# A change to a kernel

A Trainium2 kernel in raw Bass. Each change is traced through the code before it is run; then its result is given, and at the end why.

## The inputs

The reference program's inputs, by name, type and shape:

~~~text
x: float32 [32, 56, 256]
ctx_2048: float32 [32, 1500, 256]
L0_attn_Wq: float32 [256, 256]
L0_attn_Wk: float32 [16, 256]
L0_attn_Wv: float32 [16, 256]
L0_attn_Wo: float32 [256, 256]
L0_ffn_gate_w: float32 [8, 256]
L0_ffn_w1: float32 [704, 256]
L0_ffn_w3: float32 [704, 256]
L0_ffn_w2: float32 [256, 704]
L0_ffn_a1: float32 [8, 16, 256]
L0_ffn_b1: float32 [8, 704, 16]
L0_ffn_a3: float32 [8, 16, 256]
L0_ffn_b3: float32 [8, 704, 16]
L0_ffn_a2: float32 [8, 16, 704]
L0_ffn_b2: float32 [8, 256, 16]
~~~

## The kernel

This version passes the check below. Parts that the changes do not touch are left out, as marked.

~~~python
import numpy as np
import concourse.bass as bass
from concourse import mybir
from contextlib import ExitStack
F32 = mybir.dt.float32
F32R = mybir.dt.float32r
I32 = mybir.dt.int32
ALU = mybir.AluOpType
ACT = mybir.ActivationFunctionType
AX = mybir.AxisListType
B, T, D = 32, 56, 256
H, DH = 16, 16
SK = 1500
F, E, R = 704, 8, 16
# ... lines 15 to 17 left out
P = 128
KD = D // P
HB = H // KD
GR = B // 2
SLOT = 64
NCH = 4
CB = B // NCH
CT = CB * T
CG = CB // 2
KT = 125
# ... lines 28 to 32 left out
PR = 2 * T
TAIL = T - 1
NF = -(-F // P)
# ... lines 36 to 80 left out
def self_attention(nc, a):
    with ExitStack() as ctx:
        def sb(name, shape, dt=F32):
            return ctx.enter_context(nc.sbuf_tensor(name, shape, dt))
        def sem(name):
            return ctx.enter_context(nc.semaphore(name))
        cst, X, X1T = a["cst"], a["X"], a["X1T"]
        ps = a["ps"]
        def C(name, rows=P):
            lo, hi = CONST[name]
            return cst[0:rows, lo:hi]
        xT = sb("xT", [P, KD, B * T])
# ... lines 93 to 120 left out
        s_c, s_x, s_xt, s_w = sem("c_loaded"), sem("x_loaded"), sem("xT_loaded"), sem("wqk_loaded")
# ... lines 122 to 124 left out
        with nc.Block() as block:
# ... lines 126 to 140 left out
            def _(pe):
# ... lines 142 to 144 left out
                for c in range(NCH):
                    for t in range(3):
                        if c >= 2:
                            pe.wait_ge(s_cp, (c - 2) * 3 + t + 1)
                        for k in range(KD):
                            w = wqr[:, k, t * P:(t + 1) * P] if t < 2 else wk[:, k, :]
                            last = nc.tensor.matmul(ps[:, (c % 2) * 3 + t, 0:CT], w, xT[:, k, c * CT:(c + 1) * CT],
# ... lines 152 to 154 left out
            def _(dve):
# ... lines 156 to 159 left out
                for v, (dst, tab) in enumerate(((m1, "cos"), (m2, "sin"))):
                    nc.vector.tensor_tensor(dst[:], wq[:, :, v, :], C(tab).unsqueeze(1).to_broadcast([P, KD, D]),
                                            ALU.mult).then_inc(s_rot, 1)
# ... lines 163 to 165 left out
            def _(act):
                for c in range(NCH):
                    for t in range(3):
                        act.wait_ge(s_prj, c * 3 + t + 1)
                        dst = qT[:, t, c * CT:(c + 1) * CT] if t < 2 else kT[:, 0, c * CT:(c + 1) * CT]
                        nc.scalar.activation(dst, ps[:, (c % 2) * 3 + t, 0:CT], ACT.Copy).then_inc(s_cp, 1)
# ... lines 172 to 182 left out
        s_pv, s_at, s_y = sem("attended"), sem("at_ready"), sem("projected_out")
        s_ya, s_bn, s_ag, s_va, s_pw = sem("y1_ready"), sem("bn1"), sem("ag1"), sem("va1s"), sem("rstd1")
        s_xn, s_xst, s_xr, s_x1t = sem("xn1_ready"), sem("x1_stored"), sem("x1_turned"), sem("x1T_ready")
        with nc.Block() as block:
            @block.gpsimd
            def _(pool):
                def stage(i, par):
# ... lines 190 to 195 left out
                    for b in range(2):
                        nc.gpsimd.tensor_tensor(
                            kbd[:, par, b, :, :],
                            kT[:, 0:1, bass.ds(g * PR + b * T, T)].to_broadcast([P, HB, T]),
                            C("head").unsqueeze(2).to_broadcast([P, HB, T]), ALU.mult).then_inc(s_kb, 1)
                def finish(i, par):
                    g = i * 2 + par
                    pool.wait_ge(s_rd, g + 1)
                    nc.gpsimd.tensor_tensor(pn[:, par, :, 0:T], pe_[:, par, :, :],
                                            rden[:, par, :].unsqueeze(2).to_broadcast([P, H, T]),
                                            ALU.mult).then_inc(s_pn, 1)
# ... lines 207 to 221 left out
            def _(pe):
                def scores(i, par):
# ... lines 224 to 226 left out
                    for k in range(KD):
                        for b in range(2):
                            last = nc.tensor.matmul(ps[SLOT * b:SLOT * (b + 1), 2 * par + k, 0:HB * T],
                                                    qs[:, par, k, b, :], kbd[:, par, b, :, :].rearrange("p h n -> p (h n)"),
                                                    start=True, stop=True)
                    last.then_inc(s_s1, 1)
                    pe.wait_ge(s_wo, 32)
                    pe.wait_ge(s_vs, g)
                    for b in range(2):
                        for hp in range(2):
                            for k in range(KD):
                                last = nc.tensor.matmul(
                                    ps[SLOT * hp:SLOT * (hp + 1), 6, 256 + 32 * b:256 + 32 * (b + 1)],
                                    xs[:, par, k, b, :], wv[:, k, hp, :], start=(k == 0), stop=(k == KD - 1),
                                    skip_group_check=True)
                    last.then_inc(s_v, 1)
                def rest(i, par):
                    g = i * 2 + par
                    pe.wait_ge(s_pn, g + 1)
                    for hp in range(NP):
                        last = nc.tensor.transpose(ps[:, 4 + hp // 4, (hp % 4) * P:(hp % 4 + 1) * P],
                                                   pn[:, par, 2 * hp:2 * hp + 2, :].rearrange("p h n -> p (h n)"),
                                                   C("ident"))
                        if hp % 4 == 3:
                            last.then_inc(s_t1, 1)
                    pe.wait_ge(s_vs, g + 1)
                    pe.wait_ge(s_pt, (g + 1) * 2)
                    for hp in range(NP):
                        for b in range(2):
                            q = 32 * (hp % 4)
                            o = (hp // 4) * P + b * SLOT
                            last = nc.tensor.matmul(ps[q:q + 32, 6, o:o + SLOT], vs[:, par, b, :],
                                                    pts[:, hp, b * SLOT:(b + 1) * SLOT], start=True, stop=True,
                                                    skip_group_check=True)
                    last.then_inc(s_pv, 1)
                    pe.wait_ge(s_at, g + 1)
                    pe.wait_ge(s_x1t, g * KD)
                    for k in range(KD):
                        last = nc.tensor.matmul(ps[:, 7, 0:D], at[:, k, :], wo[:, k, :], start=(k == 0),
                                                stop=(k == KD - 1))
                    last.then_inc(s_y, 1)
                    pe.wait_ge(s_xn, g + 1)
                    for k in range(KD):
                        last = nc.tensor.transpose(ps[:, 7, D + k * P:D + (k + 1) * P], xn[:, k * P:(k + 1) * P],
                                                   C("ident"))
                    last.then_inc(s_xr, 1)
# ... lines 273 to 285 left out
            def _(dve):
                def soft(i, par):
# ... lines 288 to 297 left out
                    nc.vector.reduce_max(mx[:], sm[:], AX.X).then_inc(s_mx, 1)
                    dve.wait_ge(s_mx, g + 1)
                    nc.vector.tensor_tensor(sm[:], sm[:], mx[:].unsqueeze(2).to_broadcast([P, H, T]),
                                            ALU.subtract).then_inc(s_sb, 1)
                    dve.wait_ge(s_ex, g + 1)
                    nc.vector.reduce_sum(den[:, par, :], pe_[:, par, :, :], AX.X).then_inc(s_dn, 1)
                    dve.wait_ge(s_dn, g + 1)
                    nc.vector.reciprocal(rden[:, par, :], den[:, par, :]).then_inc(s_rd, 1)
                def norm(i, par):
                    g = i * 2 + par
                    dve.wait_ge(s_y, g + 1)
# ... lines 309 to 319 left out
                    dve.wait_ge(s_xr, g)
                    nc.vector.tensor_scalar(xn[:], y[:], mv[:, 0:1], rs[:, 0:1], ALU.subtract,
                                            ALU.mult).then_inc(s_xn, 1)
# ... lines 323 to 335 left out
            def _(act):
                def soft(i, par):
# ... lines 338 to 341 left out
                    nc.scalar.activation(vs[:, par, :, :].rearrange("p b n -> p (b n)"), ps[:, 6, 256:320],
                                         ACT.Copy).then_inc(s_vs, 1)
                def rest(i, par):
                    g = i * 2 + par
                    for j in range(2):
# ... lines 347 to 349 left out
                        nc.scalar.activation(pts[:, 4 * j:4 * j + 4, :].rearrange("p a n -> p (a n)"), ps[:, 4 + j, :],
                                             ACT.Copy).then_inc(s_pt, 1)
                    act.wait_ge(s_pv, g + 1)
                    act.wait_ge(s_y, g)
                    nc.scalar.activation(at[:].rearrange("p a n -> p (a n)"), ps[:, 6, 0:256],
                                         ACT.Copy).then_inc(s_at, 1)
                    act.wait_ge(s_xn, g + 1)
                    nc.scalar.activation(X[:, bass.ds(g, 1), :].rearrange("p a d -> p (a d)"), xn[:],
                                         ACT.Copy).then_inc(s_xst, 1)
                    act.wait_ge(s_xr, g + 1)
                    for k in range(KD):
                        last = nc.scalar.activation(
# ... lines 362 to 364 left out
                        last.then_inc(s_x1t, 1)
# ... lines 366 to 382 left out
def cross_attention(nc, a):
    with ExitStack() as ctx:
        def sb(name, shape, dt=F32):
            return ctx.enter_context(nc.sbuf_tensor(name, shape, dt))
        def sem(name):
            return ctx.enter_context(nc.semaphore(name))
        cst, X, X1T, ps = a["cst"], a["X"], a["X1T"], a["ps"]
        def C(name, rows=P):
# ... lines 391 to 428 left out
        s_rd, s_y0, s_y, s_bn, s_ag = sem("rden2_ready"), sem("y0_ready"), sem("y2_ready"), sem("bn2"), sem("ag2")
# ... lines 430 to 432 left out
        TB, O = 6, 7
        with nc.Block() as block:
            @block.sync
            def _(sp):
# ... lines 437 to 442 left out
                def place_queries(n, par, scored):
# ... lines 444 to 446 left out
                    for h in range(2):
                        for to in range(2):
                            rows, other = slice(64 * h, 64 * h + 64), slice(64 * to, 64 * to + 64)
# ... lines 450 to 457 left out
                def place_keys(n, par, last):
                    for k in range(KD):
                        sp.wait_ge(s_kl, n * KD + k + 1)
                        for h in range(2):
                            rows, other = slice(64 * h, 64 * h + 64), slice(64 * (1 - h), 64 * (1 - h) + 64)
                            sp.dma_start(kq[rows, par, 2 * k + h, :].bitcast(F32),
                                         kh[rows, k, :].bitcast(F32)).then_inc(s_kd[k], 16)
                            sp.dma_start(kq[other, par, 2 * k + h, :].bitcast(F32),
                                         cT[rows, k, :]).then_inc(s_kd[k], 16)
# ... lines 467 to 488 left out
            def _(pool):
# ... lines 490 to 492 left out
                def queries(n, placed):
                    if placed is not None:
                        pool.wait_ge(*placed)
                    for k in range(KD):
                        nc.gpsimd.tensor_tensor(
                            qbd[:, k, :, :], X1T[:, k:k + 1, bass.ds(n * T, T)].to_broadcast([P, HB, T]),
                            C("head4").unsqueeze(2).to_broadcast([P, HB, T]), ALU.mult).then_inc(s_q, 1)
                    pool.wait_ge(s_q, (n + 1) * KD)
                    nc.gpsimd.tensor_tensor(qh[:].rearrange("p k h n -> p (k h n)"),
                                            qbd[:].rearrange("p k h n -> p (k h n)"),
                                            zero[:].to_broadcast([P, KD * HB * T]), ALU.add).then_inc(s_qh, 1)
                    pool.wait_ge(s_qh, n + 1)
                    nc.gpsimd.tensor_tensor(qbd[:], qbd[:], qh[:].bitcast(F32), ALU.subtract).then_inc(s_ql, 1)
                def keys(n):
                    for k in range(KD):
# ... lines 508 to 511 left out
                        nc.gpsimd.tensor_tensor(cT[:, k, :], cT[:, k, :], kh[:, k, :].bitcast(F32),
                                                ALU.subtract).then_inc(s_kl, 1)
# ... lines 514 to 533 left out
            def _(pe):
                def scores(i, j, u):
# ... lines 536 to 545 left out
                    for part in range(2):
                        last = nc.tensor.matmul(
# ... lines 548 to 550 left out
                    last.then_inc(s_s, 1)
                def turn(i, j, u):
                    pe.wait_ge(s_ex, i * (STEPS * NU) + j * NU + u + 1)
                    n = j * NU + u - 1
                    if n >= 0:
                        e = COPIER[(n // NU) % 2][n % NU]
                        pe.wait_ge(s_cp[e], i * per[e] + copies(e, n // NU, n % NU))
                    elif not (isinstance(i, int) and i == 0):
                        e = COPIER[1][NU - 1]
                        pe.wait_ge(s_cp[e], i * per[e])
                    for t in range(TU):
                        last = nc.tensor.transpose(ps[0:KT, TB, t * PR:(t + 1) * PR],
                                                   pr[:, j % 2, u * UN + t * KT:u * UN + (t + 1) * KT],
                                                   cst[0:PR, 0:PR])
                    last.then_inc(s_t, 1)
                def values(i, half, piece):
# ... lines 567 to 575 left out
                    for qp in range(2):
                        c = (2 * g2 + qp) * 64
                        last = nc.tensor.matmul(ps[64 * qp:64 * (qp + 1), O, g2 * 2 * PR:(g2 + 1) * 2 * PR],
# ... lines 579 to 582 left out
                    if piece == NT - 1:
                        last.then_inc(s_pv, 1)
                def finish(i):
# ... lines 586 to 592 left out
                    for k in range(KD):
                        last = nc.tensor.transpose(ps[:, TB, k * P:(k + 1) * P],
                                                   aT[:, k, :, :].rearrange("p b n -> p (b n)"), C("ident"))
                    last.then_inc(s_at, 1)
                def body(i, first, last_body):
                    for j in range(STEPS):
# ... lines 599 to 605 left out
                        if j == 5 and not first:
# ... lines 607 to 610 left out
                        turn(i, j, 0)
# ... lines 612 to 614 left out
                        turn(i, j, 1)
                        piece(0)
                        piece(1)
                        turn(i, j, 2)
# ... lines 619 to 622 left out
                with pe.Fori(1, GR - 1) as i:
# ... lines 624 to 635 left out
            def _(dve):
                def maximum(i, j, u):
# ... lines 638 to 643 left out
                    nc.vector.reduce_max(mx[:, j % 2, u:u + 1], ps[0:PR, bank, 0:free], AX.X).then_inc(s_mx, 1)
                    if u == NU - 1:
# ... lines 646 to 648 left out
                        nc.vector.reduce_max(mx[:, j % 2, NU:NU + 1], ps[0:PR, bank, UN - TAIL:UN],
                                             AX.X).then_inc(s_mx, 1)
                        dve.wait_ge(s_mx, (n + 1) * (NU + 1))
                        nc.vector.tensor_reduce(nmx[:, j % 2:j % 2 + 1], mx[:, j % 2, :], AX.X, ALU.max,
                                                negate=True).then_inc(s_nmx, 1)
                def evacuate(i, par):
                    n = i * 2 + par
                    dve.wait_ge(s_pv, (n + 1) * 2)
                    nc.vector.tensor_tensor(om[:].rearrange("p a h n -> p (a h) n"),
                                            ps[:, O, 0:KD * 4 * T].rearrange("p (a n) -> p a n", n=T),
                                            cst_own.unsqueeze(2).to_broadcast([P, KD * 4, T]),
                                            ALU.mult).then_inc(s_om, 1)
# ... lines 661 to 663 left out
                    nc.vector.reduce_sum(aT[:, :, par, 0:T], om[:].rearrange("p a h n -> p a n h"),
                                         AX.X).then_inc(s_aT, 1)
                    dve.wait_ge(s_ex, (n + 1) * NP * NU)
                    nc.vector.reduce_sum(ssum[:, par, :], sums[:, par, :, :], AX.X).then_inc(s_ss, 1)
                def norm(i):
# ... lines 669 to 672 left out
                    nc.vector.tensor_tensor(y[:].rearrange("p (h d) -> p h d", d=DH),
                                            ps[:, TB, 0:D].rearrange("p (h d) -> p h d", d=DH),
                                            rden[:].unsqueeze(2).to_broadcast([P, H, DH]), ALU.mult).then_inc(s_y0, 1)
                def norm_stats(i):
                    dve.wait_ge(s_y0, i + 1)
                    nc.vector.tensor_tensor(y[:], y[:], X[:, bass.ds(i, 1), :].rearrange("p a d -> p (a d)"),
                                            ALU.add).then_inc(s_y, 1)
                    dve.wait_ge(s_y, i + 1)
# ... lines 681 to 686 left out
                def norm_apply(i):
                    dve.wait_ge(s_pw, i + 1)
                    nc.vector.tensor_scalar(X[:, bass.ds(i, 1), :].rearrange("p a d -> p (a d)"), y[:], mv[:, 0:1],
                                            rs[:, 0:1], ALU.subtract, ALU.mult).then_inc(s_x2, 1)
# ... lines 691 to 694 left out
                def body(i, first, last_body):
                    for j in range(STEPS):
                        if j == 4 and not first:
# ... lines 698 to 700 left out
                        if j == 5 and not first:
# ... lines 702 to 707 left out
                                copy_unit(i, j, u, dve, nc.vector.tensor_copy, "D")
                        if j == 5 and not first:
                            norm_stats(i - 1)
                        if j == 11 and not first:
# ... lines 712 to 715 left out
                with dve.Fori(1, GR - 1) as i:
# ... lines 717 to 723 left out
            def _(act):
                def emit(dst, src):
                    return nc.scalar.activation(dst, src, ACT.Copy)
# ... lines 727 to 746 left out
                with act.Fori(1, GR - 1) as i:
                    body(i, False)
                body(GR - 1, True)
def feed_forward(nc, a):
    RAW = 2
    RING = 8
    assert (NF - 2) * CT >= 2 * FP and 3 * D >= FP
    with ExitStack() as ctx:
        def sb(name, shape, dt=F32):
            return ctx.enter_context(nc.sbuf_tensor(name, shape, dt))
        def sem(name):
            return ctx.enter_context(nc.semaphore(name))
        cst, X, ps = a["cst"], a["X"], a["ps"]
        def C(name, rows=P):
            lo, hi = CONST[name]
            return cst[0:rows, lo:hi]
        w13 = sb("w13", [P, 2, KD, FP])
        a13 = sb("a13", [P, 2, KD, E * R])
        step13 = sb("step13", [P, 2, E, FP], F32R)
        raw = sb("step_raw", [P, 2, FP])
        stack = sb("stack", [P, E, 2, P], F32R)
# ... lines 768 to 770 left out
        gate = sb("gate", [P, KD, E])
        xc = sb("xc", [P, CG, D])
        xT = sb("x2T", [P, KD, CG, 2, SLOT])
        lg = sb("logits", [P, CG, E])
        l2 = sb("logits2", [P, CG, E])
        eq = sb("eq", [P, CG, E])
        cand = sb("cand", [P, CG, E])
        oh = [sb(f"first{n}", [P, CG, E]) for n in range(2)]
        top = [sb(f"top{n}", [P, CG]) for n in range(2)]
# ... lines 780 to 790 left out
        we = sb("we", [P, E, CT])
        uh = sb("u_high", [P, 2, CT], F32R)
        ul = sb("u_low", [P, 2, CT], F32R)
        um = sb("u_stacked", [P, 2, E, CT], F32R)
        si = sb("silu", [P, 2, CT])
        pg = sb("gated", [P, 3, CT])
        wt = sb("weighted", [P, RING, CT])
        acc = sb("acc", [P, NF, CT])
        u2 = raw[:, :, 0:CT]
        raws = [raw[:], acc[:].rearrange("p f n -> p (f n)")[:, 2 * CT:2 * CT + 2 * FP]
# ... lines 801 to 810 left out
        s_w0, s_w, s_low = sem("first_weights_loaded"), sem("weights_loaded"), sem("low_ready")
        s_bw = [sem(f"factors_loaded{n}") for n in range(RAW)]
        s_sk = sem("stack_ready")
        s_hi, s_stp = sem("step_high_ready"), sem("steps_ready")
        s_xc, s_xr, s_xT = sem("xc_ready"), sem("x2_turned"), sem("x2T_ready")
        s_lp, s_lg, s_r, s_e = sem("logits_done"), sem("logits_out"), sem("router"), sem("router_exp")
        s_wt, s_wT, s_bd = sem("weights_turned"), sem("wT_ready"), sem("wbd_ready")
        s_wp, s_we = sem("we_done"), sem("we_ready")
        s_up, s_uh, s_ul = sem("u_done"), sem("u_high_ready"), sem("u_low_ready")
        s_sp, s_um = sem("u_picked"), sem("u_stacked_ready")
        s_h, s_si, s_pg, s_wg, s_ac, s_u2 = (sem("hidden"), sem("silu_ready"), sem("gated_ready"),
                                             sem("weighted_ready"), sem("acc_ready"), sem("u2_done"))
        s_u2s = sem("u2_out")
        s_o, s_y, s_bn, s_ag, s_va, s_pw, s_ob = (sem("out_done"), sem("y3_ready"), sem("bn3"), sem("ag3"),
                                                  sem("va3_ready"), sem("rstd3_ready"), sem("ob_ready"))
        s_st = [sem("stored0"), sem("stored1")]
        NR = 20
        FE = [(f, e) for f0 in range(0, NF, 2) for e in range(E) for f in (f0, f0 + 1)]
        NFE = len(FE)
        LAG = 2
# ... lines 831 to 836 stand in the diff
            return c * NF * (E - 1) + sum(e > 0 for _, e in FE[:n + 1])
        with nc.Block() as block:
            @block.sync
            def _(sp):
                for dst, src in (
                        (gate[:], a["gateT"].rearrange("(k p) n -> p k n", p=P)),
                        (a13[:], a["a13T"].rearrange("v (k p) n -> p v k n", p=P)),
                        (acc[:].rearrange("p f n -> p (f n)")[:, 0:E * 2 * P], a["stack"].rearrange("p e v n -> p (e v n)"))):
                    sp.dma_start(dst, src).then_inc(s_w0, 16)
                sp.dma_start(w13[:], a["w13T"].rearrange("v (k p) n -> p v k n", p=P)).then_inc(s_w, 16)
                for e in range(RAW):
                    if e == 1:
                        sp.wait_ge(s_sk, 1)
                    sp.dma_start(raws[e], a["b13T"][:, :, e, :]).then_inc(s_bw[e], 16)
                for dst, src in (
                        (a2[:], a["a2T"].rearrange("(k p) e n -> p k e n", p=P)),
                        (b2[:], a["b2T"].rearrange("b p n -> p b n")),
                        (w2[:], a["w2T"].rearrange("(k p) n -> p k n", p=P))):
                    sp.dma_start(dst, src).then_inc(s_w, 16)
                for e in range(RAW, E):
                    sp.wait_ge(s_stp, 2 * (e - RAW + 1))
                    sp.dma_start(raws[e % RAW], a["b13T"][:, :, e, :]).then_inc(s_bw[e % RAW], 16)
                ov = a["out"].rearrange("(g two) t d -> two t g d", two=2)
                def chunk(c):
                    for gg in range(CG):
                        sp.wait_ge(s_ob, c * CG + gg + 1)
                        for par in range(2):
                            sp.dma_start(ov[par, :, bass.ds(c * CG + gg, 1), :].rearrange("t a d -> t (a d)"),
                                         ob[SLOT * par:SLOT * par + T, gg % 2, :]).then_inc(s_st[gg % 2], 16)
                chunk(0)
                with sp.Fori(1, NCH) as c:
                    chunk(c)
                for n in range(2):
                    sp.wait_ge(s_st[n], GR * 16)
# ... lines 871 to 880 stand in the diff
                            nc.gpsimd.tensor_tensor(acc[0:w, f, :], wt[0:w, (n - 2) % RING, :], wt[0:w, n % RING, :],
                                                    ALU.add).then_inc(s_ac, 1)
                        elif e > 1:
                            pool.wait_ge(s_ac, sums_done(c, n - 2))
                            nc.gpsimd.tensor_tensor(acc[0:w, f, :], acc[0:w, f, :], wt[0:w, n % RING, :],
                                                    ALU.add).then_inc(s_ac, 1)
# ... lines 887 to 931 stand in the diff
                    pe.wait_ge(s_bd, c + 1)
# ... lines 933 to 948 stand in the diff
                    def down(b):
                        n = 8 * (b // 2) + b % 2
                        pe.wait_ge(s_wg, c * NFE + n + 7)
                        for q in range(4):
                            f, e = FE[n + 2 * q]
                            last = nc.tensor.matmul(ps[32 * q:32 * q + 32, U2B + e // 4, 0:CT], a2[:, f, e, :],
                                                    wt[:, (n + 2 * q) % RING, :], start=(f == 0),
                                                    stop=(f == NF - 1), skip_group_check=True)
                        last.then_inc(s_u2, 1)
                    for n, (f, e) in enumerate(FE):
                        if n >= 2:
                            pe.wait_ge(s_si, c * NFE + n - 1)
                            pe.wait_ge(s_pg, c * NFE + n - 1)
                        if first and f == 0:
                            pe.wait_ge(s_stp, 2 * (e + 1))
                        if e == 0 and f not in EARLY:
                            for v in range(2):
                                for k in range(KD):
                                    base(f, v, k)
                        for v in range(2):
                            last = nc.tensor.matmul(ps[:, hb(f) + v, 0:CT], step13[:, v, e, f * P:(f + 1) * P],
                                                    um[:, v, e, :], start=False, stop=True, skip_group_check=True)
                        last.then_inc(s_h, 1)
                        if f % 2 == 0 and f + 2 in EARLY and 2 <= e < 2 + 2 * KD:
# ... lines 973 to 980 stand in the diff
                        for f in range(NF + 2):
                            for par in range(2):
                                cols = slice((2 * gg + par) * T, (2 * gg + par + 1) * T)
                                o = ps[SLOT * par:SLOT * par + T, OB + gg // 2, (gg % 2) * D:(gg % 2 + 1) * D]
                                last = nc.tensor.matmul(o, acc[:, f, cols] if f < NF else u2[:, f - NF, cols],
                                                        w2[:, f, :] if f < NF else b2[:, f - NF, :],
# ... lines 987 to 1021 stand in the diff
                        if n >= 2:
# ... lines 1023 to 1035 stand in the diff
                nc.vector.memset(ps[:, OB:OB + 2, :], 0.0).then_inc(s_low, 1)
                nc.vector.memset(wbd[:], 0.0).then_inc(s_low, 1)
                dve.wait_ge(s_low, 3)
                def factors(e):
                    dve.wait_ge(s_bw[e % RAW], 16 * (e // RAW + 1))
                    for v in range(2):
                        n = e * 2 + v
                        if n:
                            dve.wait_ge(s_stp, n)
                        nc.vector.tensor_scalar(high, raws[e % RAW][:, v, :], C("sign_low"), None,
                                                ALU.mult).then_inc(s_hi, 1)
                        dve.wait_ge(s_hi, n + 1)
# ... lines 1048 to 1083 stand in the diff
                        link(v.tensor_reduce(idx[:], cand[:], AX.X, ALU.min))
                        link(v.tensor_tensor(oh[n][:], cand[:], idx[:].unsqueeze(2).to_broadcast(wide), ALU.is_equal))
# ... lines 1086 to 1092 stand in the diff
                    link(v.tensor_tensor(r2[:], tt[:], r1[:], ALU.mult))
                    link(v.tensor_tensor(wB[:], oh[1][:], r2[:].unsqueeze(2).to_broadcast(wide), ALU.mult))
                    link(v.tensor_tensor(wr[:], wA[:], wB[:], ALU.add))
                    assert count[0] == NR, count[0]
                    dve.wait_ge(s_wT, c + 1)
                    v.tensor_tensor(
                        wbd[0:CG * E],
                        wT[:].rearrange("p (b n) -> p b n", n=SLOT)[:, :, 0:T].unsqueeze(1)
# ... lines 1101 to 1106 stand in the diff
                    dve.wait_ge(s_we, (c + 1) * E)
                    for n, (f, e) in enumerate(FE):
                        w = FT[f][1]
                        if first and f == 0 and e + 2 < E:
                            factors(e + 2)
                        if n >= 3:
                            dve.wait_ge(s_wg, c * NFE + n - 2)
                        dve.wait_ge(s_si, c * NFE + n + 1)
                        v.tensor_tensor(pg[:, n % 3, :], si[:, n % 2, :], ps[:, hb(f) + 1, 0:CT],
# ... lines 1116 to 1128 stand in the diff
                        dve.wait_ge(s_low, 2)
                        dve.wait_ge(s_bn, g + 1)
                        v.bn_aggr(mv[:], st[:]).then_inc(s_ag, 1)
                        dve.wait_ge(s_ag, g + 1)
                        v.tensor_scalar_add(va[:], mv[:, 1:2], EPS).then_inc(s_va, 1)
                        dve.wait_ge(s_pw, g + 1)
                        if gg >= 2:
                            dve.wait_ge(s_st[gg % 2], (c * 2 + gg // 2) * 32)
                        else:
# ... lines 1138 to 1146 stand in the diff
        a["X"] = ctx.enter_context(nc.sbuf_tensor("X", [P, GR, D], F32))
        a["ps"] = ctx.enter_context(nc.psum_tensor("ps", [P, 8, 512], F32))
        with nc.sbuf_tensor("X1T", [P, KD, B * T], F32) as X1T:
            a["X1T"] = X1T
            self_attention(nc, a)
            if upto >= 2:
                cross_attention(nc, a)
        if upto >= 3:
            feed_forward(nc, a)
        else:
            with nc.semaphore("dbg") as s, nc.Block() as block:
                @block.sync
                def _(sp):
                    ov = a["out"].rearrange("(g two) t d -> two t g d", two=2)
                    for par in range(2):
                        sp.dma_start(ov[par], a["X"][SLOT * par:SLOT * par + T, :, :]).then_inc(s, 16)
                    sp.wait_ge(s, 32)
def layouts(i):
# ... lines 1165 to 1168 left out
    def wide(m):
# ... lines 1170 to 1175 left out
    for v, n in enumerate(("L0_ffn_b1", "L0_ffn_b3")):
        rows = i[n].transpose(2, 0, 1)
        b13[:, 1, :, v, :, 0:F] = rows
        b13[:, 0, :, v, 1:, 0:F] = rows[:, :-1]
    b13 = b13.reshape(P, 2, E, FP)
    stack = np.zeros((E, R, E, 2, 2, 2, 2, R), np.float32)
    for e in range(E):
        for m in range(2):
            if e - 1 + m >= 0:
                for part in range(2):
                    for n in range(2):
                        stack[e - 1 + m, range(R), e, part, n, part, m, range(R)] = 1.0
    stack = stack.reshape(P, E, 2, P)
    return {
        "consts": constants(),
        "x": i["x"], "xT": t(i["x"].reshape(B * T, D).T),
        "ctx": i["ctx_2048"], "ctxT": t(i["ctx_2048"].transpose(0, 2, 1)),
        "wqT": t(np.stack([wq.T, wq[swap].T], 1)),
        "wkT": t(np.tile(wk, (HB, 1)).T),
        "wvT": t(np.stack([np.concatenate([wv.T, z], 1), np.concatenate([z, wv.T], 1)], 1)),
        "woT": t(i["L0_attn_Wo"].T),
        "gateT": t(i["L0_ffn_gate_w"].T),
        "w13T": wide(np.stack([i["L0_ffn_w1"].T, i["L0_ffn_w3"].T])),
        "a13T": t(np.stack([i["L0_ffn_a1"].reshape(E * R, D).T, i["L0_ffn_a3"].reshape(E * R, D).T])),
        "b13T": b13, "stack": stack,
        "a2T": a2, "b2T": b2.reshape(2, P, D), "w2T": wide(i["L0_ffn_w2"]).T.copy(),
# ... lines 1202 to 1213 left out
~~~

## The check

Each version is built for the chip and then run in the instruction-level simulator with its race detector on. The run must end, and the outputs must be finite and agree with the reference within bounds. A version can fail by a data race, a semaphore race, a deadlock, NaN or inf, wrong values, a read of memory that it has not written, or a refusal by the build. The simulator fills memory that was never written with NaN and refuses most reads of bytes that still belong to an earlier tile.

## Change 1, to the kernel above

~~~diff
--- before.py
+++ after.py
@@ -831,6 +831,11 @@
         NDN = NFE // 4
         U2B, OB = 4, 6
         EARLY = (2, 4)
+        TURN = NFE - 15
+        LOGITS = {TURN + 1: (0, 1), TURN + 2: (2, 3)}
+        UP = {TURN + 3 + n: n for n in range(4)}
+        SPLIT = TURN + 7
+        PICK = {TURN + 8 + n: (n,) for n in range(5)} | {NFE - 2: (5, 6), NFE - 1: (7,)}
         def hb(f):
             return (0, 2, OB)[f % 3]
         def sums_done(c, n):
@@ -871,10 +876,13 @@
             @block.gpsimd
             def _(pool):
                 pool.wait_ge(s_low, 3)
-                def chunk(c):
-                    pool.wait_ge(s_y, c * CG)
+                def copy_rows(c):
                     nc.gpsimd.tensor_copy(xc[:], X[:, bass.ds(c * CG, CG), :]).then_inc(s_xc, 1)
+                def chunk(c, last_chunk):
                     for n, (f, e) in enumerate(FE):
+                        if n == NFE // 3 and not last_chunk:
+                            pool.wait_ge(s_xr, c + 1)
+                            copy_rows(c + 1)
                         w = FT[f][1]
                         pool.wait_ge(s_wg, c * NFE + n + 1)
                         if e == 1:
@@ -887,45 +895,52 @@
                     for gg in range(CG):
                         pool.wait_ge(s_va, c * CG + gg + 1)
                         nc.gpsimd.tensor_tensor(rs[:], va[:], mh[:], ALU.pow).then_inc(s_pw, 1)
-                chunk(0)
-                with pool.Fori(1, NCH) as c:
-                    chunk(c)
+                copy_rows(0)
+                chunk(0, False)
+                with pool.Fori(1, NCH - 1) as c:
+                    chunk(c, False)
+                chunk(NCH - 1, True)
             @block.tensor
             def _(pe):
                 pe.wait_ge(s_w0, 16 * 3)
-                def chunk(c, first):
+                def turn(c):
                     pe.wait_ge(s_xc, c + 1)
                     for gg in range(CG):
                         for k in range(KD):
                             last = nc.tensor.transpose(ps[:, k, gg * P:(gg + 1) * P],
                                                        xc[:, gg, k * P:(k + 1) * P], C("ident"))
                     last.then_inc(s_xr, 1)
-                    pe.wait_ge(s_xT, (c + 1) * KD)
-                    for gg in range(CG):
-                        for k in range(KD):
-                            last = nc.tensor.matmul(ps[:, 2, gg * E:(gg + 1) * E],
-                                                    xT[:, k, gg, :, :].rearrange("p b n -> p (b n)"),
-                                                    gate[:, k, :], start=(k == 0), stop=(k == KD - 1),
-                                                    skip_group_check=True)
-                    last.then_inc(s_lp, 1)
+                def logits(c, gg):
+                    if gg == 0:
+                        pe.wait_ge(s_xT, (c + 1) * KD)
+                    for k in range(KD):
+                        last = nc.tensor.matmul(ps[:, 0, gg * E:(gg + 1) * E],
+                                                xT[:, k, gg, :, :].rearrange("p b n -> p (b n)"),
+                                                gate[:, k, :], start=(k == 0), stop=(k == KD - 1),
+                                                skip_group_check=True)
+                    if gg == CG - 1:
+                        last.then_inc(s_lp, 1)
+                def up(c, n):
+                    v, k = n // KD, n % KD
+                    last = nc.tensor.matmul(ps[:, 1 - v, v * SLOT:v * SLOT + CT], a13[:, v, k, :],
+                                            xT[:, k, :, :, 0:T], start=(k == 0), stop=(k == KD - 1),
+                                            skip_group_check=True)
+                    if n == 2 * KD - 1:
+                        last.then_inc(s_up, 1)
+                def pick(c, e, first=False):
+                    if e == 0:
+                        if first:
+                            pe.wait_ge(s_sk, 1)
+                        pe.wait_ge(s_ul, (c + 1) * 2)
                     for v in range(2):
-                        for k in range(KD):
-                            last = nc.tensor.matmul(ps[:, v, 0:CT], a13[:, v, k, :], xT[:, k, :, :, 0:T],
-                                                    start=(k == 0), stop=(k == KD - 1))
-                    last.then_inc(s_up, 1)
-                    if first:
-                        pe.wait_ge(s_sk, 1)
-                    pe.wait_ge(s_uh, (c + 1) * 2)
-                    pe.wait_ge(s_ul, (c + 1) * 2)
-                    for e in range(E):
-                        for v in range(2):
-                            n = e * 2 + v
-                            if n >= 4:
-                                pe.wait_ge(s_um, c * 2 * E + n - 3)
-                            nc.tensor.matmul(ps[:, 4 + n % 4, 0:CT], stack[:, e, 0, :], uh[:, v, :], start=True,
-                                             stop=False)
-                            nc.tensor.matmul(ps[:, 4 + n % 4, 0:CT], stack[:, e, 1, :], ul[:, v, :], start=False,
-                                             stop=True).then_inc(s_sp, 1)
+                        n = e * 2 + v
+                        if n >= 2:
+                            pe.wait_ge(s_um, c * 2 * E + n - 1)
+                        nc.tensor.matmul(ps[:, v, 0:CT], stack[:, e, 0, :], uh[:, v, :], start=True, stop=False)
+                        nc.tensor.matmul(ps[:, v, 0:CT], stack[:, e, 1, :], ul[:, v, :], start=False,
+                                         stop=True).then_inc(s_sp, 1)
+                def weights(c):
+                    pe.wait_ge(s_um, (c + 1) * 2 * E)
                     pe.wait_ge(s_r, (c + 1) * NR)
                     nc.tensor.transpose(ps[0:CG * E, 3, 0:P], wr[:].rearrange("p g e -> p (g e)"),
                                         C("ident")).then_inc(s_wt, 1)
@@ -933,16 +948,22 @@
                     for e in range(E):
                         if e >= 4:
                             pe.wait_ge(s_we, c * E + e - 3)
-                        else:
-                            pe.wait_ge(s_um, (c + 1) * 2 * E - 3 + e)
                         lo = CONST["expert"][0] + e
-                        nc.tensor.matmul(ps[:, 4 + e % 4, 0:CT],
+                        nc.tensor.matmul(ps[:, e % 4, 0:CT],
                                          cst[:, lo:lo + 1].to_broadcast([P, P]),
                                          wbd[:].rearrange("p g b n -> p (g b n)"), start=True,
                                          stop=True).then_inc(s_wp, 1)
+                turn(0)
+                for gg in range(CG):
+                    logits(0, gg)
+                for n in range(2 * KD):
+                    up(0, n)
+                for e in range(E):
+                    pick(0, e, True)
+                weights(0)
+                pe.wait_ge(s_w, 16 * 4)
+                def chunk(c, first, last_chunk):
                     pe.wait_ge(s_we, (c + 1) * E)
-                    if first:
-                        pe.wait_ge(s_w, 16 * 4)
                     def base(f, v, k):
                         nc.tensor.matmul(ps[:, hb(f) + v, 0:CT], w13[:, v, k, f * P:(f + 1) * P],
                                          xT[:, k, :, :, 0:T], start=(k == 0), stop=False, skip_group_check=True)
@@ -973,8 +994,21 @@
                             base(f + 2, (e - 2) // KD, (e - 2) % KD)
                         if n > 8 and n % 8 in (1, 2):
                             down((n // 8 - 1) * 2 + n % 8 - 1)
+                        if not last_chunk:
+                            if n == TURN:
+                                turn(c + 1)
+                            for gg in LOGITS.get(n, ()):
+                                logits(c + 1, gg)
+                            if n in UP:
+                                up(c + 1, UP[n])
+                            for expert in PICK.get(n, ()):
+                                pick(c + 1, expert)
                     for b in range(NDN - 2, NDN):
                         down(b)
+                    if not last_chunk:
+                        pe.wait_ge(s_si, (c + 1) * NFE)
+                        pe.wait_ge(s_pg, (c + 1) * NFE)
+                        weights(c + 1)
                     pe.wait_ge(s_ac, sums_done(c, NFE - 1))
                     pe.wait_ge(s_u2s, (c + 1) * 2)
                     for gg in range(CG):
@@ -987,35 +1021,46 @@
                                                         start=(f == 0), stop=(f == NF + 1), skip_group_check=True)
                         if gg % 2:
                             last.then_inc(s_o, 1)
-                chunk(0, True)
-                with pe.Fori(1, NCH) as c:
-                    chunk(c, False)
+                chunk(0, True, False)
+                with pe.Fori(1, NCH - 1) as c:
+                    chunk(c, False, False)
+                chunk(NCH - 1, False, True)
             @block.scalar
             def _(act):
                 act.wait_ge(s_w0, 16 * 3)
                 nc.scalar.activation(stack[:].rearrange("p e v n -> p (e v n)"),
                                      acc[:].rearrange("p f n -> p (f n)")[:, 0:E * 2 * P],
                                      ACT.Copy).then_inc(s_sk, 1)
-                def chunk(c):
+                def rows(c):
                     act.wait_ge(s_xr, c + 1)
                     for k in range(KD):
                         nc.scalar.activation(xT[:, k, :, :, :].rearrange("p g b n -> p (g b n)"), ps[:, k, :],
                                              ACT.Copy).then_inc(s_xT, 1)
+                def high_parts(c):
                     act.wait_ge(s_up, c + 1)
                     for v in range(2):
-                        nc.scalar.activation(uh[:, v, :], ps[:, v, 0:CT], ACT.Copy, scale=2.0).then_inc(s_uh, 1)
-                    for e in range(E):
-                        for v in range(2):
-                            n = e * 2 + v
-                            act.wait_ge(s_sp, c * 2 * E + n + 1)
-                            nc.scalar.activation(um[:, v, e, :], ps[:, 4 + n % 4, 0:CT], ACT.Copy).then_inc(s_um, 1)
+                        nc.scalar.activation(uh[:, v, :], ps[:, 1 - v, v * SLOT:v * SLOT + CT], ACT.Copy,
+                                             scale=2.0).then_inc(s_uh, 1)
+                def picked(c, e):
+                    for v in range(2):
+                        act.wait_ge(s_sp, c * 2 * E + e * 2 + v + 1)
+                        nc.scalar.activation(um[:, v, e, :], ps[:, v, 0:CT], ACT.Copy).then_inc(s_um, 1)
+                def exponential(c):
                     act.wait_ge(s_r, c * NR + 10)
                     nc.scalar.activation(tt[:], dif[:], ACT.Exp).then_inc(s_e, 1)
+                def weights(c):
                     act.wait_ge(s_wt, c + 1)
                     nc.scalar.activation(wT[:], ps[0:CG * E, 3, 0:P], ACT.Copy).then_inc(s_wT, 1)
                     for e in range(E):
                         act.wait_ge(s_wp, c * E + e + 1)
-                        nc.scalar.activation(we[:, e, :], ps[:, 4 + e % 4, 0:CT], ACT.Copy).then_inc(s_we, 1)
+                        nc.scalar.activation(we[:, e, :], ps[:, e % 4, 0:CT], ACT.Copy).then_inc(s_we, 1)
+                rows(0)
+                high_parts(0)
+                for e in range(E):
+                    picked(0, e)
+                exponential(0)
+                weights(0)
+                def chunk(c, last_chunk):
                     for n, (f, e) in enumerate(FE):
                         w = FT[f][1]
                         act.wait_ge(s_h, c * NFE + n + 1)
@@ -1023,13 +1068,26 @@
                             act.wait_ge(s_pg, c * NFE + n - 1)
                         nc.scalar.activation(si[0:w, n % 2, :], ps[0:w, hb(f), 0:CT],
                                              ACT.Silu).then_inc(s_si, 1)
+                        if not last_chunk:
+                            if n == TURN:
+                                rows(c + 1)
+                            if n == SPLIT:
+                                high_parts(c + 1)
+                            for expert in PICK.get(n, ()):
+                                picked(c + 1, expert)
+                    if not last_chunk:
+                        exponential(c + 1)
                     act.wait_ge(s_u2, (c + 1) * NDN)
                     for h in range(2):
                         nc.scalar.activation(u2[:, h, :], ps[:, U2B + h, 0:CT], ACT.Copy,
                                              scale=2.0).then_inc(s_u2s, 1)
-                chunk(0)
-                with act.Fori(1, NCH) as c:
-                    chunk(c)
+                    if not last_chunk:
+                        act.wait_ge(s_wg, (c + 1) * NFE)
+                        weights(c + 1)
+                chunk(0, False)
+                with act.Fori(1, NCH - 1) as c:
+                    chunk(c, False)
+                chunk(NCH - 1, True)
             @block.vector
             def _(dve):
                 nc.vector.memset(mh[:], -0.5).then_inc(s_low, 1)
@@ -1048,36 +1106,25 @@
                         nc.vector.scalar_tensor_tensor(out=step13[:, v, e, :], in0=raws[e % RAW][:, v, :],
                                                        scalar=C("sign"), in1=high.bitcast(F32), op0=ALU.mult,
                                                        op1=ALU.subtract).then_inc(s_stp, 1)
-                def chunk(c, first):
-                    count = [0]
+                v = nc.vector
+                wide = [P, CG, E]
+                def chain(c, done):
+                    count = [done]
                     def link(ins):
                         count[0] += 1
                         ins.then_inc(s_r, 1)
                         dve.wait_ge(s_r, c * NR + count[0])
-                    v = nc.vector
-                    wide = [P, CG, E]
-                    def weigh(n):
-                        dve.wait_ge(s_pg, c * NFE + n + 1)
-                        if n >= RING:
-                            m = n - RING
-                            dve.wait_ge(s_ac, sums_done(c, m + (2 if FE[m][1] == 0 else 0)))
-                            dve.wait_ge(s_u2, c * NDN + m // 8 * 2 + m % 2 + 1)
-                        v.tensor_tensor(wt[:, n % RING, :], pg[:, n % 3, :], we[:, FE[n][1], :],
-                                        ALU.mult).then_inc(s_wg, 1)
+                    return link, count
+                def choose(c):
                     dve.wait_ge(s_lp, c + 1)
-                    link(v.tensor_copy(lg[:].rearrange("p g e -> p (g e)"), ps[:, 2, 0:CG * E]))
-                    for n in range(2):
-                        dve.wait_ge(s_uh, c * 2 + n + 1)
-                        v.scalar_tensor_tensor(out=ul[:, n, :], in0=ps[:, n, 0:CT], scalar=2.0,
-                                               in1=uh[:, n, :].bitcast(F32), op0=ALU.mult,
-                                               op1=ALU.subtract).then_inc(s_ul, 1)
+                    link, count = chain(c, 0)
+                    link(v.tensor_copy(lg[:].rearrange("p g e -> p (g e)"), ps[:, 0, 0:CG * E]))
                     link(v.tensor_copy(l2[:], lg[:]))
                     for n in range(2):
-                        src = l2
-                        link(v.reduce_max(top[n][:], src[:], AX.X))
+                        link(v.reduce_max(top[n][:], l2[:], AX.X))
                         if n == 1:
                             link(v.tensor_tensor(dif[:], top[1][:], top[0][:], ALU.subtract))
-                        link(v.tensor_tensor(eq[:], src[:], top[n][:].unsqueeze(2).to_broadcast(wide), ALU.is_equal))
+                        link(v.tensor_tensor(eq[:], l2[:], top[n][:].unsqueeze(2).to_broadcast(wide), ALU.is_equal))
                         link(v.scalar_tensor_tensor(out=cand[:], in0=eq[:], scalar=-float(E),
                                                     in1=C("iota").unsqueeze(1).to_broadcast(wide), op0=ALU.mult,
                                                     op1=ALU.add))
@@ -1086,7 +1133,16 @@
                         if n == 0:
                             link(v.scalar_tensor_tensor(out=l2[:], in0=oh[0][:], scalar=-3.0e38, in1=lg[:],
                                                         op0=ALU.mult, op1=ALU.add))
+                    assert count[0] == NR - 6, count[0]
+                def low_parts(c):
+                    for n in range(2):
+                        dve.wait_ge(s_uh, c * 2 + n + 1)
+                        v.scalar_tensor_tensor(out=ul[:, n, :], in0=ps[:, 1 - n, n * SLOT:n * SLOT + CT], scalar=2.0,
+                                               in1=uh[:, n, :].bitcast(F32), op0=ALU.mult,
+                                               op1=ALU.subtract).then_inc(s_ul, 1)
+                def weights(c):
                     dve.wait_ge(s_e, c + 1)
+                    link, count = chain(c, NR - 6)
                     link(v.tensor_scalar_add(t1[:], tt[:], 1.0))
                     link(v.reciprocal(r1[:], t1[:]))
                     link(v.tensor_tensor(wA[:], oh[0][:], r1[:].unsqueeze(2).to_broadcast(wide), ALU.mult))
@@ -1101,6 +1157,18 @@
                         .to_broadcast([CG * E, CG, 2, T]),
                         C("grp", CG * E).unsqueeze(2).unsqueeze(3).to_broadcast([CG * E, CG, 2, T]),
                         ALU.mult).then_inc(s_bd, 1)
+                choose(0)
+                low_parts(0)
+                weights(0)
+                def chunk(c, first, last_chunk):
+                    def weigh(n):
+                        dve.wait_ge(s_pg, c * NFE + n + 1)
+                        if n >= RING:
+                            m = n - RING
+                            dve.wait_ge(s_ac, sums_done(c, m + (2 if FE[m][1] == 0 else 0)))
+                            dve.wait_ge(s_u2, c * NDN + m // 8 * 2 + m % 2 + 1)
+                        v.tensor_tensor(wt[:, n % RING, :], pg[:, n % 3, :], we[:, FE[n][1], :],
+                                        ALU.mult).then_inc(s_wg, 1)
                     if first:
                         factors(0)
                         factors(1)
@@ -1116,13 +1184,20 @@
                                         ALU.mult).then_inc(s_pg, 1)
                         if n > 0:
                             weigh(n - 1)
+                        if not last_chunk:
+                            if n == TURN + 4:
+                                choose(c + 1)
+                            if n == SPLIT:
+                                low_parts(c + 1)
                     weigh(NFE - 1)
+                    if not last_chunk:
+                        weights(c + 1)
                     for gg in range(CG):
                         g = c * CG + gg
                         if gg % 2 == 0:
                             dve.wait_ge(s_o, c * 2 + gg // 2 + 1)
                         dve.wait_ge(s_ob, g)
-                        v.tensor_tensor(y, ps[:, OB + gg // 2, (gg % 2) * D:(gg % 2 + 1) * D], xc[:, gg, :],
+                        v.tensor_tensor(y, ps[:, OB + gg // 2, (gg % 2) * D:(gg % 2 + 1) * D], X[:, bass.ds(g, 1), :].rearrange("p a d -> p (a d)"),
                                         ALU.add).then_inc(s_y, 1)
                         dve.wait_ge(s_y, g + 1)
                         v.bn_stats(st[:], y).then_inc(s_bn, 1)
@@ -1138,9 +1213,10 @@
                             dve.wait_ge(s_st[gg % 2], c * 64)
                         v.tensor_scalar(ob[:, gg % 2, :], y, mv[:, 0:1], rs[:, 0:1], ALU.subtract,
                                         ALU.mult).then_inc(s_ob, 1)
-                chunk(0, True)
-                with dve.Fori(1, NCH) as c:
-                    chunk(c, False)
+                chunk(0, True, False)
+                with dve.Fori(1, NCH - 1) as c:
+                    chunk(c, False, False)
+                chunk(NCH - 1, False, True)
 def program(nc, a, upto=3):
     with ExitStack() as ctx:
         a["cst"] = ctx.enter_context(nc.sbuf_tensor("cst", [P, CW], F32))
~~~

### Trace

**1. Hunks.**
- a. New TURN, LOGITS, UP, SPLIT, PICK.
- b. Pool: `copy_rows(c + 1)` writes `xc` at `n == NFE // 3` after `s_xr`; the `s_y` wait goes.
- c. Pool loop peeled. PE front part split into `turn` (banks 0,1), `logits` (bank 2 to 0), `up` (bank `1 - v`, column `v * SLOT`), `pick` (banks 4-7 to 0,1; `s_uh` wait dropped), `weights` (new `s_um` wait).
- d. Expert weights go from banks 4-7 to 0-3; prologue for chunk 0.
- e. PE runs the front part of chunk c+1 inside the FE loop, and `weights(c + 1)` after `down`.
- f. PE loop peeled; ACT split into `rows`, `high_parts`, `picked`, `exponential`, `weights`.
- g. The ACT pieces are placed in the loop; new `s_wg` wait.
- h, i, j. DVE split into `choose`, `low_parts`, `weights`, with a prologue.
- k. The DVE pieces are placed in the loop; the residual reads `X` instead of `xc`.
- l. DVE loop peeled.

**2. Numbers.** CB=8, CT=448, CG=4, NF=6, NFE=48. TURN=33, LOGITS at 34 and 35, UP at 36-39, SPLIT=40, PICK {41:0, 42:1, 43:2, 44:3, 45:4, 46:(5,6), 47:7}. FE[n] has f0=2·(n//16), e=(n%16)//2, f=f0+n%2. For n≥32, f is 4 (banks 2,3) or 5 (banks 6,7). Banks 0,1 serve f=0 and f=3, last at n=31. `choose` has 2 + 7 + 5 links, where each n has reduce_max, eq, cand, idx, oh, plus dif or l2: 2+6+6=14=NR-6. The count agrees.

**3. May `turn(c+1)` overwrite banks 0,1 at n=33?** PE at n=33 waits `s_si` and `s_pg` ≥ c·48+32, which covers the Silu (bank 0) and the `pg` product (bank 1) of n=31. Both readers have finished.

**4. `xc`.** The copy at n=16 waits `s_xr >= c+1`, so `turn(c)` has read it. DVE no longer reads `xc`. `X` is printed only as read in this function, so the residual `X[:, ds(g,1), :]` holds the same data.

**5. `xT` overwritten by `rows(c+1)` while `base` still needs it?** `base(4,…)` is early, at f=2 with e=2..5 (n=20..26). `base(5,…)` runs at n=33 (f=5, e=0), before `turn` in the same trip. `rows` waits on `s_xr`, incremented by the last transpose. The Trainium skill, "PSUM — Partial Sum Buffer", states that matmuls start and complete in program order, so all reads of `xT` precede it. `logits` waits `s_xT >= (c+1)·KD` for its argument, so both banks are drained before bank 0 is rewritten.

**6. `logits` against `up` in bank 0.** Logits occupy bank 0, columns 0:32. In `up`, n=0,1 give v=0, so bank 1, columns 0:448. Then n=2,3 give v=1, so bank 0, columns 64:512. The bytes are disjoint from the logits, but the bank and all four quadrants are the same. The reader is
`dve.wait_ge(s_lp, c + 1)` … `v.tensor_copy(lg…, ps[:, 0, 0:CG * E])`.
Is this read ordered against the bank-0 matmuls of `up`? `up` contains no wait.
- Prologue: PE issues `logits(0, 0..3)`, increments `s_lp`, then issues four `up` matmuls straight away. DVE has only its memsets and `s_low` ahead of `choose(0)`, so the copy is released by `s_lp` while `up` n=0..3 execute. No semaphore connects the copy to `up(0,2)` or `up(0,3)` in either direction: PE's next wait on a DVE semaphore is `s_ul`, in `pick`.
- Loop, c=0: DVE runs `choose(1)` at n=37, after `pg` of n=37 has made `s_pg`=38. PE issues `up(1,2)` at n=38 after waiting only for `s_pg >= 37`, and `up(1,3)` at n=39 after `s_pg >= 38`. Both values are reached before `choose`. DVE in turn does not wait on `s_up` before the copy.

The same page states that a TensorE write and a VectorE read in one bank × quadrant collide even at disjoint columns. In the earlier version the logits sat in bank 2 while `up` used banks 0,1. This is an unordered bank conflict, met in the prologue of chunk 0 and in every later chunk. The values themselves survive `start=True`, which clears bits and not data.

**7. ACT against DVE on the `up` results.** `high_parts` v=1 reads bank 0 after `s_up`, and nothing orders it after the `lg` copy either. ACT waits only `s_up` in the prologue. In the loop at n=40 it has waited `s_pg >= c·48+39`, the product of n=38, which DVE issues after `choose` with its `s_r` self-waits, so the loop case is closed. The prologue case is a second unordered pair in bank 0. `low_parts` n=0 reads bank 1 while ACT reads bank 0, and n=1 waits `s_uh`=2. Those are clean.

**8. `pick`.** At e=0 it waits `s_ul >= (c+1)·2`. That implies `s_uh` and also `choose`, which precedes `low_parts` on DVE, so the dropped wait is covered. For n≥2 it waits `s_um >= 16c+n-1`, the copy of n-2 from the same bank. Is `um[:, v, e]` overwritten early? Its last readers are n=32+2e and 33+2e. For e=4 that is 41 (picked at 45), e=5 is 43 (46), e=6 is 45 (46), e=7 is 47, where `pick` comes after the step matmuls in the trip. `picked` waits `s_sp`, which lands after those matmuls.

**9. Deadlock?** PE at n=41 waits `s_ul`. DVE `low_parts` at n=40 needs `s_uh`. ACT `high_parts` at n=40 needs `s_up` from n=39 and `s_h`=41 from n=40. All of these come earlier. Within a trip, ACT's Silu(n) precedes `picked`, and PE increments `s_h` before `pick`. In the tail:
- `down(10)` waits `s_wg >= 47` and `down(11)` waits ≥48, met by `weigh(47)`.
- DVE `weights` needs `s_e`, and ACT's `exponential` needs only `s_r`=10 from `choose`.
- ACT copies `u2`, then waits `s_wt`, which PE gives after `s_r`=20.
- PE's `s_we` waits for e≥4 are met by ACT's `weights`.

No cycle appears.

**10. Tail banks and buffers.** PE `weights(c+1)` writes bank 3, then banks 0-3, after `s_si` and `s_pg` ≥ 48(c+1) and `s_um` ≥ 16(c+2). The matmul for e=3 into bank 3 follows `s_bd`, which follows `s_wT`. `we` is rewritten after `s_wg >= (c+1)·NFE`. The next chunk's `base` into banks 0,1 follows `s_we >= (c+2)·E`. The order between the next chunk's early `base(2)` into banks 6,7 and the norm's reads follows from `s_pg` waits behind DVE's norm section.

**11. `high`.** Its declaration is among the lines left out, so any aliasing with `uh`/`ul` is not judged. `factors` runs only for n≤14 of chunk 0, before SPLIT.

**12. Weighing.** The waits form no cycle and the data flow gives the right values. The one fault that needs no unlucky schedule is in step 6: the DVE copy of logits from bank 0 has no ordering against the `up` matmuls into bank 0, first in the prologue. The ACT read in step 7 is a second such pair. The race detector is expected to report a PSUM bank conflict. A pass would require it to compare bytes only.

Verdict before the run: it fails with a data race (chance of passing: 22 in 100).

### Result

The version failed with a data race.

~~~text
PsumBankConflict: PSUM bank conflict (core 0): DVE READ(ps) and the earlier PE WRITE(ps) both use PSUM bank 0, partitions 0-31, and nothing orders them: the earlier instruction is PE instruction #6924 and engine DVE is only synchronized with PE instructions through #6920.
Prior Instruction I-5660 :  PE Matmult out=[dt.float32@ps_set+64:[[4096, 128], [1, 448]]] in=[dt.float32@x2T_set+512:[[1024, 128], [64, 8], [1, 56]], dt.float32@a13_set+384:[[512, 128], [1, 128]]] start_tensor_calc=False stop_tensor_calc=True tile_size=(128, 128) tile_position=(0, 0)  update:S[u_done]++1
Current Instruction I-7883 : DVE TensorCopy wait:S[logits_done]>=1 out=[dt.float32@logits_set:[[32, 128], [1, 32]]] in=[dt.float32@ps_set:[[4096, 128], [1, 32]]]  update:S[router]++1
~~~

## Trying a fix

Step 6 found this pair: PE #6924 is the last prologue `up`, writing 448 columns from `ps_set+64` and raising `u_done`; I-7883 is the `lg` copy, ordered only through #6920, the last `logits` matmul. A wait for `s_r` before `up` enters bank 0 also closes step 7's ACT pair through `s_up`.

~~~diff
--- before.py
+++ after.py
@@ -923,4 +923,6 @@
                 def up(c, n):
                     v, k = n // KD, n % KD
+                    if n == KD:
+                        pe.wait_ge(s_r, c * NR + 1)
                     last = nc.tensor.matmul(ps[:, 1 - v, v * SLOT:v * SLOT + CT], a13[:, v, k, :],
                                             xT[:, k, :, :, 0:T], start=(k == 0), stop=(k == KD - 1),
~~~

The first link of `choose(c)` is the bank-0 copy and raises `s_r` to `c * NR + 1`, so both bank-0 `up` matmuls follow it, and ACT follows them through `s_up`. Later links are ordered after the counted one. For a deadlock, `choose(c + 1)` would have to need PE work beyond trip 38; it needs only trips up to 37. The main risk is a second fault that the first report hid in the moved tail or in left-out aliases. Chance of passing: 84 in 100.

The patched version passed the check.

The run confirms that one wait before `up` enters bank 0 clears the reported conflict and that no deadlock or hidden fault follows in the check; the patched version was not run on a chip. It cures the fault. What it gives up includes the overlap of `choose`'s first copy with the two bank-0 `up` matmuls. All the rest of the change stays. The wait serves the prologue and the loop alike.

## Why change 1 failed

The rule is in the Trainium skill, "PSUM — Partial Sum Buffer": two engines that access one bank × quadrant at the same time collide even at disjoint columns. Before the change the logits sat in bank 2, which the `up` matmuls did not write, so the `lg` copy needed no order against them.

A chip would be harmed whenever the accesses overlap in time: that page gives `PSUM_COLLISION` and wrong reads (not run).

The trace in hindsight. Step 6 decided it and named the reported pair, in the prologue. Step 2's "2 + 7 + 5 links" is false: the split is 2 + 6 + 6, as its next clause says, and the total of 14 stands.

The result settles step 12's doubt: the detector reported two accesses to disjoint columns, so it does not compare bytes only. Step 7's second pair, ACT's bank-0 read against the `lg` copy, is closed in the patched version, because `s_up` now fires after the `s_r` wait. That wait also closes step 6's loop case, which the message does not report. Step 11 left the declaration of `high` unjudged because it is left out.

To carry over. When a change packs two results into one PSUM bank at different columns, check that semaphores order every two accesses by different engines to one quadrant of that bank, whether they read or write, and two reads as well. Disjoint columns in one bank × quadrant do not protect.
